# Order of the sync queue's DMAs: prefetch of the next group's mask, activations and context, the slot padding, and the streaming of expert W2 pieces

A Trainium2 kernel in raw Bass, reviewed for correctness before it was run.

## The reference

~~~python
import numpy as np
import jax
import jax.numpy as jnp
def _softmax(x, axis=-1):
    return jax.nn.softmax(x, axis=axis)
def _gelu(x):
    return jax.nn.gelu(x, approximate=True)
def _silu(x):
    return jax.nn.silu(x)
def _sigmoid(x):
    return jax.nn.sigmoid(x)
def _layernorm(x, axis=-1, eps=1e-05):
    m = jnp.mean(x, axis=axis, keepdims=True)
    v = jnp.var(x, axis=axis, keepdims=True)
    return (x - m) / jnp.sqrt(v + eps)
def _scatter_add(tgt, idx, src, axis=0):
    return tgt.at[idx].add(src)
def _segment_sum(src, seg, n):
    return jax.ops.segment_sum(src, seg, n)
kernel_name = 'mk_xattn_ffn_d1_seqx_r4_6858bc'
def setup_inputs(seed: int=0):
    np.random.seed(seed)
    _w = jnp.asarray
    def _rec_inputs():
        import jax
        import jax.numpy as jnp
        _rk = jax.random.key(seed)
        x = -0.0002928 + 1 * jax.random.normal(jax.random.fold_in(_rk, 1), (8, 256, 256), jnp.float32)
        _lenS = 256 - jax.random.randint(jax.random.fold_in(_rk, 7), (8,), 0, max(1, 256 // 4) + 1, jnp.int32)
        _lenS2 = 120 - jax.random.randint(jax.random.fold_in(_rk, 8), (8,), 0, max(1, 120 // 4) + 1, jnp.int32)
        _ctx_1024P = jax.random.normal(jax.random.fold_in(_rk, 11), (8, 16, 256), jnp.float32)
        _ctx_1024c = jax.random.dirichlet(jax.random.fold_in(_rk, 511), 0.3 * jnp.ones((16,), jnp.float32), (8, 120))
        _ctx_1024t = jnp.einsum('bsk,bkd->bsd', _ctx_1024c, _ctx_1024P)
        _ctx_1024t = _ctx_1024t * jax.lax.rsqrt(jnp.mean(jnp.square(_ctx_1024t)) + 1e-12) * 0.953939
        ctx_1024 = -1.39393e-06 + 0.999914 * (_ctx_1024t + 0.3 * jax.random.normal(jax.random.fold_in(_rk, 611), (8, 120, 256), jnp.float32))
        _validS = jnp.arange(256)[None, :] < _lenS[:, None]
        _validS2 = jnp.arange(120)[None, :] < _lenS2[:, None]
        _causal = jnp.tril(jnp.ones((256, 256), dtype=bool))
        mask_BxSxS2_bk1 = jnp.broadcast_to(_validS2[:, None, :], (8, 256, 120))
        return (x, ctx_1024, mask_BxSxS2_bk1)
    x, ctx_1024, mask_BxSxS2_bk1 = _rec_inputs()
    def _L0_xattn_setup():
        import jax, jax.numpy as jnp
        import numpy as np
        B, T, C = (2, 512, 256)
        H, DQK, DV = (16, 64, 64)
        def _split_heads(x, d):
            b, t, _ = x.shape
            return x.reshape(b, t, H, d).transpose(0, 2, 1, 3)
        key = jax.random.key(seed)
        ks = jax.random.split(key, 8)
        s = 0.03
        Q = jax.random.normal(ks[0], (B, T, C), jnp.float32)
        K = jax.random.normal(ks[1], (B, T, C), jnp.float32)
        V = jax.random.normal(ks[2], (B, T, C), jnp.float32)
        mask = jnp.broadcast_to(jnp.triu(jnp.ones((T, T), bool), 1), (B, T, T))
        Wq = jax.random.normal(ks[3], (C, H * DQK), jnp.float32) * s
        Wk = jax.random.normal(ks[4], (C, H * DQK), jnp.float32) * s
        Wv = jax.random.normal(ks[5], (C, H * DV), jnp.float32) * s
        Wo = jax.random.normal(ks[6], (H * DV, C), jnp.float32) * s
        bq = jnp.zeros((H * DQK,), jnp.float32)
        bk = jnp.zeros((H * DQK,), jnp.float32)
        bv = jnp.zeros((H * DV,), jnp.float32)
        bo = jnp.zeros((C,), jnp.float32)
        return {'Q': Q, 'K': K, 'V': V, 'mask': mask, 'Wq': Wq, 'bq': bq, 'Wk': Wk, 'bk': bk, 'Wv': Wv, 'bv': bv, 'Wo': Wo, 'bo': bo}
    _L0_xattn_all = _L0_xattn_setup()
    _L0_xattn_in = {k: v for k, v in _L0_xattn_all.items() if k in ('Wq', 'bq', 'Wk', 'bk', 'Wv', 'bv', 'Wo', 'bo')}
    del _L0_xattn_all
    def _L0_ffn_setup():
        import jax, jax.numpy as jnp
        import numpy as np
        B, S, H = (2, 512, 256)
        F = 1024
        E = 8
        TOP_K = 2
        SHARED_SCALE = 0.1
        EPS = 1e-09
        def _moe_forward(x3, Wg, W1, b1, W2, b2, Ws1, bs1, Ws2, bs2):
            b, s, h = x3.shape
            x = x3.reshape(-1, h)
            T = x.shape[0]
            logits = x @ Wg
            probs = jax.nn.softmax(logits, axis=-1)
            vals, idx = jax.lax.top_k(probs, TOP_K)
            weights = vals / (jnp.sum(vals, axis=-1, keepdims=True) + EPS)
            cw = jnp.zeros((T, E), dtype=x.dtype).at[jnp.arange(T)[:, None], idx].set(weights)
            hpre = jnp.einsum('th,ehf->tef', x, W1) + b1
            act = jax.nn.silu(hpre)
            y = jnp.einsum('tef,efh->teh', act, W2) + b2
            out = jnp.einsum('te,teh->th', cw, y)
            shared = jax.nn.silu(x @ Ws1 + bs1) @ Ws2 + bs2
            out = out + SHARED_SCALE * shared
            return out.reshape(b, s, h)
        key = jax.random.key(seed)
        ks = jax.random.split(key, 10)
        sc = 0.02
        return {'hidden_states': jax.random.normal(ks[0], (B, S, H), dtype=jnp.float32), 'Wg': jax.random.normal(ks[1], (H, E), dtype=jnp.float32) * sc, 'W1': jax.random.normal(ks[2], (E, H, F), dtype=jnp.float32) * sc, 'b1': jnp.zeros((E, F), dtype=jnp.float32), 'W2': jax.random.normal(ks[3], (E, F, H), dtype=jnp.float32) * sc, 'b2': jnp.zeros((E, H), dtype=jnp.float32), 'Ws1': jax.random.normal(ks[4], (H, F), dtype=jnp.float32) * sc, 'bs1': jnp.zeros((F,), dtype=jnp.float32), 'Ws2': jax.random.normal(ks[5], (F, H), dtype=jnp.float32) * sc, 'bs2': jnp.zeros((H,), dtype=jnp.float32)}
    _L0_ffn_all = _L0_ffn_setup()
    _L0_ffn_in = {k: v for k, v in _L0_ffn_all.items() if k in ('Wg', 'W1', 'b1', 'W2', 'b2', 'Ws1', 'bs1', 'Ws2', 'bs2')}
    del _L0_ffn_all
    return {'x': x, 'ctx_1024': ctx_1024, 'mask_BxSxS2_bk1': mask_BxSxS2_bk1, 'L0_xattn_Wq': _L0_xattn_in['Wq'], 'L0_xattn_bq': _L0_xattn_in['bq'], 'L0_xattn_Wk': _L0_xattn_in['Wk'], 'L0_xattn_bk': _L0_xattn_in['bk'], 'L0_xattn_Wv': _L0_xattn_in['Wv'], 'L0_xattn_bv': _L0_xattn_in['bv'], 'L0_xattn_Wo': _L0_xattn_in['Wo'], 'L0_xattn_bo': _L0_xattn_in['bo'], 'L0_ffn_Wg': _L0_ffn_in['Wg'], 'L0_ffn_W1': _L0_ffn_in['W1'], 'L0_ffn_b1': _L0_ffn_in['b1'], 'L0_ffn_W2': _L0_ffn_in['W2'], 'L0_ffn_b2': _L0_ffn_in['b2'], 'L0_ffn_Ws1': _L0_ffn_in['Ws1'], 'L0_ffn_bs1': _L0_ffn_in['bs1'], 'L0_ffn_Ws2': _L0_ffn_in['Ws2'], 'L0_ffn_bs2': _L0_ffn_in['bs2']}
def reference(x, ctx_1024, mask_BxSxS2_bk1, L0_xattn_Wq, L0_xattn_bq, L0_xattn_Wk, L0_xattn_bk, L0_xattn_Wv, L0_xattn_bv, L0_xattn_Wo, L0_xattn_bo, L0_ffn_Wg, L0_ffn_W1, L0_ffn_b1, L0_ffn_W2, L0_ffn_b2, L0_ffn_Ws1, L0_ffn_bs1, L0_ffn_Ws2, L0_ffn_bs2):
    import jax
    import jax.numpy as jnp
    def _L0_xattn_ref(Q, K, V, mask, Wq, bq, Wk, bk, Wv, bv, Wo, bo):
        import jax, jax.numpy as jnp
        import numpy as np
        B, T, C = (2, 512, 256)
        H, DQK, DV = (16, 64, 64)
        def _split_heads(x, d):
            b, t, _ = x.shape
            return x.reshape(b, t, H, d).transpose(0, 2, 1, 3)
        q = _split_heads(Q @ Wq + bq, DQK)
        k = _split_heads(K @ Wk + bk, DQK)
        v = _split_heads(V @ Wv + bv, DV)
        scores = jnp.einsum('bhqd,bhkd->bhqk', q, k) / jnp.sqrt(jnp.float32(DQK))
        scores = jnp.where(mask[:, None, :, :], -jnp.inf, scores)
        weights = jax.nn.softmax(scores, axis=-1)
        attn = jnp.einsum('bhqk,bhkd->bhqd', weights, v)
        out = attn.transpose(0, 2, 1, 3).reshape(Q.shape[0], Q.shape[1], H * DV)
        return out @ Wo + bo
    def _L0_ffn_ref(hidden_states, Wg, W1, b1, W2, b2, Ws1, bs1, Ws2, bs2):
        import jax, jax.numpy as jnp
        import numpy as np
        B, S, H = (2, 512, 256)
        F = 1024
        E = 8
        TOP_K = 2
        SHARED_SCALE = 0.1
        EPS = 1e-09
        def _moe_forward(x3, Wg, W1, b1, W2, b2, Ws1, bs1, Ws2, bs2):
            b, s, h = x3.shape
            x = x3.reshape(-1, h)
            T = x.shape[0]
            logits = x @ Wg
            probs = jax.nn.softmax(logits, axis=-1)
            vals, idx = jax.lax.top_k(probs, TOP_K)
            weights = vals / (jnp.sum(vals, axis=-1, keepdims=True) + EPS)
            cw = jnp.zeros((T, E), dtype=x.dtype).at[jnp.arange(T)[:, None], idx].set(weights)
            hpre = jnp.einsum('th,ehf->tef', x, W1) + b1
            act = jax.nn.silu(hpre)
            y = jnp.einsum('tef,efh->teh', act, W2) + b2
            out = jnp.einsum('te,teh->th', cw, y)
            shared = jax.nn.silu(x @ Ws1 + bs1) @ Ws2 + bs2
            out = out + SHARED_SCALE * shared
            return out.reshape(b, s, h)
        return _moe_forward(hidden_states, Wg, W1, b1, W2, b2, Ws1, bs1, Ws2, bs2)
    x = x + _L0_xattn_ref(_layernorm(x, axis=-1), ctx_1024, ctx_1024, mask_BxSxS2_bk1, L0_xattn_Wq, L0_xattn_bq, L0_xattn_Wk, L0_xattn_bk, L0_xattn_Wv, L0_xattn_bv, L0_xattn_Wo, L0_xattn_bo)
    x = x + _L0_ffn_ref(_layernorm(x, axis=-1), L0_ffn_Wg, L0_ffn_W1, L0_ffn_b1, L0_ffn_W2, L0_ffn_b2, L0_ffn_Ws1, L0_ffn_bs1, L0_ffn_Ws2, L0_ffn_bs2)
    return x
_drawn_inputs = setup_inputs
def setup_inputs(seed=0):
    import zlib
    import numpy as np
    out = dict(_drawn_inputs(seed))
    spreads = {'L0_xattn_bq': (0.0, 0.61),
     'L0_xattn_bk': (0.0, 0.8),
     'L0_xattn_bv': (0.0, 0.1),
     'L0_xattn_bo': (0.0, 0.1),
     'L0_ffn_b1': (0.0, 0.334),
     'L0_ffn_b2': (0.0, 0.1),
     'L0_ffn_bs1': (0.0, 0.8),
     'L0_ffn_bs2': (0.0, 0.8)}
    factors = {'L0_ffn_Ws1': 5.721, 'L0_ffn_Ws2': 5.41}
    for name, (base, spread) in spreads.items():
        noise = np.random.default_rng([zlib.crc32(name.encode()), seed]).standard_normal(out[name].shape)
        drawn = base * np.exp(spread * noise) if base else spread * noise
        out[name] = jnp.asarray(drawn.astype(out[name].dtype))
    for name, factor in factors.items():
        out[name] = (out[name] * factor).astype(out[name].dtype)
    return out
~~~

## The kernel before

This version deadlocked:

~~~text
DeadlockException: Deadlock detected!
simulate(): machine quiescent with 27 timeline(s) still parked — deadlock:
  core 0 I-1277: parked on SemWait { wait: SyncWait { sync_type: semaphore, id: 108, ant_name: Some("xg_in"), wait_mode: sem_ge_imm, wait_value: Some(32), wait_reg: None }, receive_overhead_ns: 7 }
  core 0 I-1278: parked on DeviceAcquire { device: Engine { engine: DVE, component: WAIT_STAGE }, role: OTHER, parts: DeviceParts { mask: 65535, mode: 0 } }
  core 0 I-1280: parked on DeviceAcquire { device: Engine { engine: DVE, component: WAIT_STAGE }, role: OTHER, parts: DeviceParts { mask: 65535, mode: 0 } }
  core 0 I-4136: parked on DeviceAcquire { device: Engine { engine: Activation, component: WAIT_STAGE }, role: OTHER, parts: DeviceParts { mask: 65535, mode: 0 } }
  core 0 I-4136: parked on SemWait { wait: SyncWait { sync_type: semaphore, id: 138, ant_name: Some("mx"), wait_mode: sem_ge_imm, wait_value: Some(9), wait_reg: None }, receive_overhead_ns: 8 }
  core 0 I-4137: parked on DeviceAcquire { device: Engine { engine: Activation, component: WAIT_STAGE }, role: OTHER, parts: DeviceParts { mask: 65535, mode: 0 } }
  core 0 I-4138: parked on DeviceAcquire { device: Engine { engine: Activation, component: WAIT_STAGE }, role: OTHER, parts: DeviceParts { mask: 65535, mode: 0 } }
  core 0 I-4139: parked on DeviceAcquire { device: Engine { engine: Activation, component: WAIT_STAGE }, role: OTHER, parts: DeviceParts { mask: 65535, mode: 0 } }
[cut]
~~~

Parts that the change does not touch are left out, as marked.

~~~python
import concourse.bass as bass
from concourse import mybir
from contextlib import ExitStack
F32 = mybir.dt.float32
F32R = mybir.dt.float32r
BF16 = mybir.dt.bfloat16
I32 = mybir.dt.int32
U32 = mybir.dt.uint32
U8 = mybir.dt.uint8
ALU = mybir.AluOpType
ACT = mybir.ActivationFunctionType
AX = mybir.AxisListType
def xattn_moe_kernel(nc, x, ctx_in, mask, wq, bq, wk, bk, wv, bv, wo, bo,
                     wg, w1, b1, w2, b2, ws1, bs1, ws2, bs2, out):
    B, S, C = x.shape
    SK = ctx_in.shape[1]
    HD = wq.shape[1]
    D = 64
    P = 128
    KC = C // P
    PAIRS = HD // P
    TILES = B * S // P
    GB = 2
    G = B // GB
    GT = TILES // G
    QT = S // P
    GW = GT * P
    N = G * PAIRS
    EPS = 1e-5
    SHARED = 0.1
    SCALE = D ** -0.5
    NE = wg.shape[1]
    F = w1.shape[2]
    NF = F // P
    TE = TILES * NE
    NBLK = 2 * TILES + NE - 1
    NOBODY = B * S
    ROW = C + 9
    MASKED = -1e30
    U = 4
    XU = 6
    WCOLS = KC * HD
    HALF = HD // 2
    NBIAS = 3 * PAIRS + NF + NE * NF
    es = ExitStack()
    with es:
        def sem(name):
            return es.enter_context(nc.semaphore(name))
        def sb(name, shape, dt, stack=es):
            return stack.enter_context(nc.sbuf_tensor(name, shape, dt))
# ... lines 51 to 53 left out
        r = ExitStack()
        xrows = sb("xrows", [P, TILES, ROW], F32, r)
        r.close()
        hh_hi = sb("hh_hi", [P, 2, NF, P], F32R)
        hh_lo = sb("hh_lo", [P, 2, NF, P], F32R)
        _xr = sb("xrows_rest", [P, TILES * ROW - 4 * NF * P], F32)
        w = ExitStack()
        wv_lo, wv_hi = sb("wv_lo", [P, WCOLS], F32R, w), sb("wv_hi", [P, WCOLS], F32R, w)
# ... lines 62 to 72 left out
        xT_lo = sb("xT_lo", [P, KC, GW], F32R)
        xg = sb("xg", [P, GT, C], F32)
        bias_t = sb("bias_t", [P, NBIAS], F32)
        brows = sb("brows", [NBIAS, P], F32)
        bo_bc = sb("bo_bc", [P, C], F32)
        bs2_bc = sb("bs2_bc", [P, C], F32)
        padrow = sb("padrow", [P, ROW], F32)
        startsi = sb("startsi", [P, NE], I32)
        ebi = sb("ebi", [P, 2, NBLK], I32)
        lg = sb("lg", [P, TILES, NE], F32)
        wg_raw = sb("wg_raw", [P, KC, NE], F32)
# ... lines 84 to 96 left out
        onesb = sb("onesb", [P, P], BF16)
        iotas = sb("iotas", [P, NE + TILES + NBLK], I32)
        ones8 = sb("ones8", [P, NE], F32)
        reset = sb("reset", [P, NE, TILES], F32)
        CW = 512
        NPIECES = NE * NF * C // CW
        W2_AT = [{0: 0, 1: 0, 4: 0, 5: 0, 6: 0, 12: 2, 20: 2, 26: 2}.get(n, 0 if n > 27 else 2 if n % PAIRS in (0, 7) else 1) for n in range(N)]
        assert sum(W2_AT) == NPIECES
        w2s = nc.dram_tensor("w2s", (2 * NE * P, NF * C), F32, kind="Internal").ap()
        slots = nc.dram_tensor("slots", (NBLK * P, ROW), F32, kind="Internal").ap()
        z = ExitStack()
        zg_hi = sb("zg_hi", [P, G - 1, KC, GW], F32R, z)
        zg_lo = sb("zg_lo", [P, G - 1, KC, GW], F32R, z)
        a = ExitStack()
        ctxb = sb("ctxb", [SK, GB, C], F32, a)
        masku = sb("masku", [P, GT, SK], U8, a)
        maskb = sb("maskb", [P, GT, SK], BF16, a)
        cT_hi = sb("cT_hi", [P, KC, GB * SK], F32R, a)
        cT_lo = sb("cT_lo", [P, KC, GB * SK], F32R, a)
        vals = sb("vals", [SK, GB, HD], F32, a)
        qh = sb("qh", [P, 2, GW], F32, a)
        kh = sb("kh", [P, 2, GB * SK], F32, a)
        pT = sb("pT", [SK, 2, GT, P], F32, a)
        pr = sb("pr", [P, 2, 2, GT, SK], F32, a)
        a.close()
        z.close()
        zs = ExitStack()
        zs_front = sb("zs_front", [P, (2 * (G - 1) - 1) * KC * GW], F32, zs)
        praw = sb("praw", [P, 2, CW], F32, zs)
        zs.close()
        zm = ExitStack()
        hbT = sb("hbT", [P, 2, NF, P], F32, zm)
        b2_bc = sb("b2_bc", [P, NE, C], F32, zm)
        xsT = sb("xsT", [P, 2, KC, P], F32, zm)
        yb = sb("yb", [P, 2, C], F32, zm)
        yw = sb("yw", [P, 2, C], F32, zm)
        b1_col = sb("b1_col", [P, 2, NF], F32, zm)
        zrest = sb("zrest", [P, 2 * (G - 1) * KC * GW - 2 * NF * P - NE * C - 2 * KC * P - 4 * C - 2 * NF], F32, zm)
        am = ExitStack()
        xs = sb("xs", [P, XU, ROW], F32, am)
        rt = {n: sb("rt_" + n, [P, TILES, NE], F32, am) for n in ("d", "p", "eq", "oh1", "oh2", "p2", "tmp")}
        rm = {n: sb("rm_" + n, [P, TILES], F32, am) for n in ("m", "sum", "rs", "m1", "t1", "m2", "t2", "den", "rden", "w1", "w2", "p1", "p2")}
        assign = sb("assign", [P, NE, TILES], BF16, am)
        inc = sb("inc", [P, NE, TILES], F32, am)
        pos = sb("pos", [P, NE, TILES], F32, am)
        falling = sb("falling", [P, NE], F32, am)
        blockno = sb("blockno", [P, NBLK], F32, am)
        cnti = sb("cnti", [P, NE], I32, am)
        blocks = sb("blocks", [P, NE], F32, am)
        ends = sb("ends", [P, NE], F32, am)
        starts = sb("starts", [P, NE], F32, am)
        cmpb = sb("cmpb", [P, NBLK, NE - 1], F32, am)
        ebf = sb("ebf", [P, NBLK], F32, am)
        place = sb("place", [P, 2, TILES], I32, am)
        nop = sb("nop", [P, 1], F32, am)
        am.close()
        zm.close()
        ps = ExitStack()
        def pb(name):
            return ps.enter_context(nc.psum_tensor(name, [P, 512], F32))
        bank_q, bank_k, bank_m, bank_o = pb("bank_q"), pb("bank_k"), pb("bank_m"), pb("bank_o")
        bank_s = [pb("bank_s0"), pb("bank_s1")]
        bank_t = [pb("bank_t0"), pb("bank_t1")]
        ps.close()
        bank_d = [bank_q, bank_k, bank_t[0], bank_t[1]]
        bank_h, bank_x, bank_y = bank_s, bank_o, bank_m
        names = """pad padded ve brow_in b_t biased bo_in bq_s xg_in mask_in ctx_in w_hi w_lo w_lo_pool wg_in wg_s bs2_in bs2_s const zeros iot
                   ln1 xbo xt ct xt_hi xt_lo ct_hi ct_lo vp v_act v_dve mb qk_q qk_k q_s k_s
                   sc mx ex rc nrm tp pt pv a_hi a_lo wo_d x2 ln2 dv_st dv_ag dv_rs
                   ztp z_hi z_lo lgt lgc xb2 ws1_in ws2_in ws1_hi ws1_lo ws2_hi ws2_lo hp silu h_hi h_lo_pool h_lo_dve yp ysum outst
                   rexp rdve rpre scat placed ebready b2in we_in we_ready xsT_p xsT_c g1 b1_c hsilu hh_hi_s hh_lo_s p_in p_hi p_lo p_hi_out p_lo_out g2 yadd yw_s added nopped""".split()
        s = {n: sem(n) for n in names}
        wraw_in = [sem(f"wraw_in{i}") for i in range(7)]
        w1_in = [sem(f"w1_in{i}") for i in range(U)]
        xs_in = [sem(f"xs_in{i}") for i in range(XU)]
        x_v = x.rearrange("b (t p) c -> p (b t) c", p=P)
        m_v = mask.rearrange("b (t p) k -> p (b t) k", p=P)
        ctx_v = ctx_in.rearrange("b k c -> k b c")
        out_f = out.rearrange("b s c -> (b s) c")
        out_v = out.rearrange("b (t p) c -> p (b t) c", p=P)
        rows_v = lambda w: w.rearrange("(k p) n -> p k n", p=P)
        halves = lambda t, h: t[:, :].rearrange("p (k n) -> p k n", k=KC)[:, :, h * HALF:(h + 1) * HALF]
        PIECES = []
        for name, h in (("k", 0), ("q", 0), ("v", 0), ("v", 1), ("q", 1), ("k", 1)):
            src, homes = {"q": (wq, (wq_raw, wq_lo, wq_hi)), "k": (wk, (wk_raw, wk_lo, wk_hi)), "v": (wv, (wv_raw, wv_lo, wv_hi))}[name]
            PIECES.append((rows_v(src)[:, :, h * HALF:(h + 1) * HALF],) + tuple(halves(t, h) for t in homes))
        PIECES.append((rows_v(wo),) + tuple(t[:, :].rearrange("p (k n) -> p k n", n=C) for t in (wo_raw, wo_lo, wo_hi)))
        cols = lambda t, n: t[:, :].rearrange("p (k n) -> p k n", n=n)
        w1_home = [t[:, :].rearrange("p (k f) -> p k f", k=KC) for t in (wq_raw, w1b1, wo_raw, w1b3)]
        hT_hi, hT_lo = aT_hi, aT_lo
        w2_hi, w2_lo = (v[:, :, :].rearrange("p a n -> p (a n)").rearrange("p (r f c) -> p r f c", r=2, f=NF) for v in (aT_hi, aT_lo))
        ph, pl = zg_hi[:, G - 2, :, :], zg_lo[:, G - 2, :, :]
        NP = NF * C // CW
        w2_cols = lambda half, c: w2s[(half * NE + c // NP) * P:(half * NE + c // NP + 1) * P, c % NP * CW:(c % NP + 1) * CW]
        sh = xg[:, :, :].rearrange("p t c -> p (t c)").rearrange("p (r n) -> p r n", r=2)
        bqk = bias_t[:, 0:3 * PAIRS].rearrange("p (i a) -> p i a", i=3)
        bs1c = bias_t[:, 3 * PAIRS:3 * PAIRS + NF]
        b1_all = bias_t[:, 3 * PAIRS + NF:].rearrange("p (e f) -> p e f", e=NE)
        def x_banks(g):
            return bank_q, bank_k if g else bank_o
        def zT(lo, g):
            if g == G - 1:
                return xT_lo if lo else xT_hi
            return (zg_lo if lo else zg_hi)[:, g, :, :]
        def three(o, st, mo, first, last):
            nc.tensor.matmul(o, st(0), mo(0), start=first, stop=False)
            nc.tensor.matmul(o, st(0), mo(1), start=False, stop=False)
            return nc.tensor.matmul(o, st(1), mo(0), start=False, stop=last)
        def ln2_stat(g):
            return 2 * g + 2 if g < G - 1 else 2 * G - 1
        def ln1_stat(g):
            return 2 * g - 1 if g else 0
        def z_pairs(g):
            return (3, 4, 5) if g + 1 < G - 1 else (5, 6, 7)
        POOL_LO = NF + NF // 2
        def wait_h_lo(eng, n):
            if n < POOL_LO:
                eng.wait_ge(s["h_lo_pool"], n + 1)
            else:
                eng.wait_ge(s["h_lo_dve"], n - POOL_LO + 1)
        at_assign, at_exp = [], []
        with nc.Block() as block:
            @block.sync
            def _(sp):
                def load_piece(i):
                    src, raw, _, _ = PIECES[i]
                    sp.dma_start(raw, src).then_inc(wraw_in[i], 16)
                def load_expert(e):
                    for half, home in enumerate((w2_hi, w2_lo)):
                        sp.dma_start(home[:, e % 2, :, :].bitcast(F32), w2s[(half * NE + e) * P:(half * NE + e + 1) * P, :]
                                     .rearrange("p (f c) -> p f c", f=NF)).then_inc(s["we_in"], 16)
                def load_raw(c):
                    if c >= 2:
                        sp.wait_ge(s["p_lo_out"], 16 * (c - 1))
                    q = CW // C * (c % NP)
                    sp.dma_start(praw[:, c % 2, :].rearrange("p (k n) -> p k n", n=C),
                                 w2[c // NP].rearrange("(k p) n -> p k n", p=P)[:, q:q + CW // C, :]).then_inc(s["p_in"], 16)
                def store_halves(c):
                    sp.wait_ge(s["p_hi"], c + 1)
                    sp.dma_start(w2_cols(0, c), ph[:, c % 2, :].bitcast(F32)).then_inc(s["p_hi_out"], 16)
                    sp.wait_ge(s["p_lo"], c + 1)
                    sp.dma_start(w2_cols(1, c), pl[:, c % 2, :].bitcast(F32)).then_inc(s["p_lo_out"], 16)
                def store(g):
                    sp.wait_ge(s["ysum"], GT * (g + 1))
                    sp.dma_start(out_v[:, g * GT:(g + 1) * GT, :], xall[:, g * GT:(g + 1) * GT, :]).then_inc(s["outst"], 16)
                sp.dma_start(xg[:, :, :], x_v[:, 0:GT, :]).then_inc(s["xg_in"], 16)
                sp.dma_start(ctxb[:, :, :], ctx_v[:, 0:GB, :]).then_inc(s["ctx_in"], 16)
                for i in range(2):
                    load_piece(i)
                sp.dma_start(masku[:, :, :], m_v[:, 0:GT, :]).then_inc(s["mask_in"], 16)
                for i in range(2, 7):
                    load_piece(i)
                for c in range(2):
                    load_raw(c)
                for n in range(N):
                    for c in range(sum(W2_AT[:n]), sum(W2_AT[:n + 1])):
                        store_halves(c)
                        if c + 2 < NPIECES:
                            load_raw(c + 2)
                    g = (n + 1) // PAIRS
                    if n % PAIRS == PAIRS - 1 and g < G:
                        sp.wait_ge(s["mb"], g)
                        sp.dma_start(masku[:, :, :], m_v[:, g * GT:(g + 1) * GT, :]).then_inc(s["mask_in"], 16)
                        sp.wait_ge(s["xt"], g * KC)
                        sp.wait_ge(s["xbo"], 2 * g)
                        sp.dma_start(xg[:, :, :], x_v[:, g * GT:(g + 1) * GT, :]).then_inc(s["xg_in"], 16)
                        sp.wait_ge(s["ct"], g)
                        sp.dma_start(ctxb[:, :, :], ctx_v[:, g * GB:(g + 1) * GB, :]).then_inc(s["ctx_in"], 16)
                        if g == 1:
                            sp.wait_ge(s["pad"], 2)
                            sp.dma_start(slots.rearrange("(b p) n -> p b n", p=P), padrow[:, :].rearrange("p (a n) -> p a n", a=1)
                                         .broadcast_to([P, NBLK, ROW])).then_inc(s["padded"], 16)
                sp.wait_ge(s["vp"], 4 * G)
                sp.dma_start(cols(wv_raw, F), rows_v(ws1)).then_inc(s["ws1_in"], 16)
                sp.wait_ge(s["qk_k"], N)
                sp.dma_start(cols(wk_raw, C), rows_v(ws2)).then_inc(s["ws2_in"], 16)
                store(0)
                sp.wait_ge(s["ebready"], 1)
                for i in range(3):
                    e = sp.value_load(ebi[0:1, 0, i:i + 1], min_val=0, max_val=NE - 1)
                    sp.dma_start(w1_home[i], w1[bass.ds(e, 1), :, :].rearrange("a (k p) n -> p (a k) n", p=P)).then_inc(w1_in[i], 16)
                store(1)
                sp.wait_ge(s["hp"], 3 * NF)
                sp.dma_start(b2_bc[:, :, :], b2.rearrange("(a e) c -> a e c", a=1).broadcast_to([P, NE, C])).then_inc(s["b2in"], 16)
                store(2)
                sp.wait_ge(s["scat"], 2 * TILES * 16)
                for i in range(3):
                    sp.dma_start(xs[:, i, :], slots[i * P:(i + 1) * P, :]).then_inc(xs_in[i], 16)
                sp.wait_ge(s["yp"], G * GT)
                sp.wait_ge(s["p_hi_out"], 16 * NPIECES)
                sp.wait_ge(s["p_lo_out"], 16 * NPIECES)
                for e in range(2):
                    load_expert(e)
                store(3)
                for e in range(NE):
                    if e >= 2:
                        sp.wait_ge(s["g2"], 1 + sp.value_load(startsi[0:1, e - 1:e], min_val=0, max_val=NBLK))
                        load_expert(e)
                    sp.wait_ge(s["we_in"], 32 * (e + 1))
                    sp.sem_inc(s["we_ready"], 1)
                sp.wait_ge(s["outst"], 16 * G)
            @block.gpsimd
            def _(pool):
                pool.dma_start(bo_bc[:, :], bo.rearrange("(a n) -> a n", a=1).broadcast_to([P, C])).then_inc(s["bo_in"], 16)
                pool.dma_start(bs2_bc[:, :], bs2.rearrange("(a n) -> a n", a=1).broadcast_to([P, C])).then_inc(s["bs2_in"], 16)
                def rsqrt(stat):
                    pool.wait_ge(s["dv_ag"], stat * GT + GT)
                    nc.gpsimd.tensor_tensor(vareps[:, :], mv[:, :, 1], epst[:, :], ALU.add).then_inc(s["ve"], 1)
                    pool.wait_ge(s["ve"], stat + 1)
                    nc.gpsimd.tensor_tensor(rstd[:, :], vareps[:, :], mhalf[:, :], ALU.pow).then_inc(s["dv_rs"], 1)
                def add_row(dst, src, row, done):
                    nc.gpsimd.tensor_tensor(dst, src, row[:, :].rearrange("p (a c) -> p a c", a=1).broadcast_to([P, 2, C]),
                                            ALU.add).then_inc(s[done], 1)
                def add_bo(g, h):
                    add_row(xall[:, g * GT + 2 * h:g * GT + 2 * h + 2, :], xg[:, 2 * h:2 * h + 2, :], bo_bc, "xbo")
                def add_bs2(g, h):
                    pool.wait_ge(s["ln2"], GT * (g + 1))
                    xa = xall[:, g * GT + 2 * h:g * GT + 2 * h + 2, :]
                    add_row(xa, xa, bs2_bc, "xb2")
                def piece_lo(i, part=slice(None)):
                    pool.wait_ge(s["w_hi"], i + 1 + (part.start or 0) // 2)
                    raw, low, high = (v[:, part, :] for v in PIECES[i][1:])
                    nc.gpsimd.tensor_tensor(low, raw, high.bitcast(F32), ALU.subtract).then_inc(s["w_lo_pool"], 1)
                def scale(n):
                    for h in range(2):
                        pool.wait_ge(s["rc"], 2 * n + h + 1)
                        pt = pr[:, n % 2, h, :, :]
                        nc.gpsimd.tensor_tensor(pt, pt, rsum[:, n % 2, h, :].rearrange("p (t a) -> p t a", a=1).broadcast_to([P, GT, SK]),
                                                ALU.mult).then_inc(s["nrm"], 1)
                def split_piece(c):
                    pool.wait_ge(s["p_in"], 16 * (c + 1))
                    if c >= 2:
                        pool.wait_ge(s["p_hi_out"], 16 * (c - 1))
                    nc.gpsimd.tensor_copy(ph[:, c % 2, :], praw[:, c % 2, :]).then_inc(s["p_hi"], 1)
                    pool.wait_ge(s["p_hi"], c + 1)
                    nc.gpsimd.tensor_tensor(pl[:, c % 2, :], praw[:, c % 2, :], ph[:, c % 2, :].bitcast(F32), ALU.subtract).then_inc(s["p_lo"], 1)
                def shared_lo(name, raw, low, high, c):
                    pool.wait_ge(s[name + "_hi"], c + 1)
                    q = slice(c * 512, (c + 1) * 512)
                    nc.gpsimd.tensor_tensor(low[:, q], raw[:, q], high[:, q].bitcast(F32), ALU.subtract).then_inc(s[name + "_lo"], 1)
                nc.gpsimd.memset(mhalf[:, :], -0.5).then_inc(s["zeros"], 1)
                nc.gpsimd.memset(epst[:, :], EPS).then_inc(s["zeros"], 1)
                nc.gpsimd.memset(ident[:, :], 0.0).then_inc(s["zeros"], 1)
                nc.gpsimd.memset(identb[:, :], 0.0).then_inc(s["zeros"], 1)
                pool.wait_ge(s["zeros"], 4)
                for m in (ident, identb):
                    nc.gpsimd.affine_select(out=m[:, :], in_=m[:, :], compare_op=ALU.not_equal, fill=1.0, base=0,
                                            pattern=[[-1, P]], channel_multiplier=1).then_inc(s["const"], 1)
                rsqrt(0)
                piece_lo(0)
                pool.wait_ge(s["bo_in"], 16)
                pool.wait_ge(s["xg_in"], 16)
                for h in range(2):
                    add_bo(0, h)
                for i in (4, 5):
                    piece_lo(i)
                nc.gpsimd.iota(iotas[:, 0:NE], pattern=[[-1, NE]], base=NE, channel_multiplier=0).then_inc(s["iot"], 1)
                nc.gpsimd.iota(iotas[:, NE:NE + TILES], pattern=[[P, TILES]], base=0, channel_multiplier=1).then_inc(s["iot"], 1)
                nc.gpsimd.iota(iotas[:, NE + TILES:], pattern=[[1, NBLK]], base=0, channel_multiplier=0).then_inc(s["iot"], 1)
                nc.gpsimd.memset(onesb[:, :], 1.0).then_inc(s["iot"], 1)
                nc.gpsimd.memset(ones8[:, :], 1.0).then_inc(s["iot"], 1)
                nc.gpsimd.memset(reset[:, :, :], 1.0).then_inc(s["iot"], 1)
                nc.gpsimd.memset(padrow[:, :], 0.0).then_inc(s["pad"], 1)
                pool.wait_ge(s["iot"], 6)
                nc.gpsimd.affine_select(out=below[:, :], in_=onesb[:, :], compare_op=ALU.is_gt, fill=0.0, base=0,
                                        pattern=[[1, P]], channel_multiplier=-1).then_inc(s["iot"], 1)
                nc.gpsimd.memset(reset[:, :, 0:1], 0.0).then_inc(s["iot"], 1)
                pool.wait_ge(s["pad"], 1)
                nc.gpsimd.memset(padrow[:, C:C + 1].bitcast(I32), NOBODY).then_inc(s["pad"], 1)
                for n in range(N):
                    g, p = n // PAIRS, n % PAIRS
                    scale(n)
                    if n in (1, 4, 5, 6):
                        c = (1, 4, 5, 6).index(n)
                        piece_lo(6, slice(2 * c, 2 * c + 2))
                    if n == 2:
                        pool.wait_ge(s["bs2_s"], 1)
                    if g and p == 1:
                        rsqrt(ln2_stat(g - 1))
                    if g + 1 < G and p in (2, 3):
                        pool.wait_ge(s["xg_in"], 16 * (g + 2))
                        add_bo(g + 1, p - 2)
                    if g + 1 < G and p == 4:
                        rsqrt(ln1_stat(g + 1))
                    if g and p in ((5, 6) if g + 1 < G else (3, 4)):
                        add_bs2(g - 1, p - (5 if g + 1 < G else 3))
                    if g + 1 == G and 2 <= p < 6:
                        shared_lo("ws1", wv_raw, wv_lo, wv_hi, p - 2)
                    for c in range(sum(W2_AT[:n]), sum(W2_AT[:n + 1])):
                        split_piece(c)
                for c in range(4):
                    shared_lo("ws2", wk_raw, wk_lo, wk_hi, c)
                rsqrt(ln2_stat(G - 1))
                def hidden_lo(n):
                    pool.wait_ge(s["h_hi"], n + 1)
                    nc.gpsimd.tensor_tensor(hT_lo[:, n % NF, :], sh[:, n % 2, :], hT_hi[:, n % NF, :].bitcast(F32),
                                            ALU.subtract).then_inc(s["h_lo_pool"], 1)
                hidden_lo(0)
                hidden_lo(1)
                for h in range(2):
                    add_bs2(G - 1, h)
                for n in range(2, POOL_LO):
                    hidden_lo(n)
                pool.wait_ge(s["placed"], 1)
                pool.wait_ge(s["padded"], 16)
                for t in range(TILES):
                    for c in range(2):
                        nc.gpsimd.indirect_dma_start(
                            out=slots, out_offset=bass.IndirectOffsetOnAxis(ap=place[:, c, t:t + 1].bitcast(U32), axis=0),
                            in_=xrows[:, t, :], in_offset=None).then_inc(s["scat"], 16)
                nc.gpsimd.memset(nop[:, :], 0.0).then_inc(s["nopped"], 1)
                last_token = pool.to_reg(B * S - 1)
                pool.wait_ge(s["outst"], 16 * G)
                for i in range(NBLK):
                    pool.wait_ge(s["yw_s"], i + 1)
                    if i:
# ... lines 413 to 415 left out
                    nc.gpsimd.indirect_dma_start(
                        out=out_f, out_offset=bass.IndirectOffsetOnAxis(ap=xs[:, i % XU, C:C + 1].bitcast(U32), axis=0),
                        in_=yw[:, i % 2, :], in_offset=None, bounds_check=last_token, oob_is_err=False,
                        compute_op=ALU.add).then_inc(s["added"], 16)
                pool.wait_ge(s["added"], 16 * NBLK)
            @block.vector
            def _(dve):
# ... lines 423 to 439 left out
                def add_mask(g):
                    if g:
                        dve.wait_ge(s["sc"], g * PAIRS)
                    dve.wait_ge(s["mask_in"], 16 * (g + 1))
                    nc.vector.tensor_scalar(maskb[:, :, :], masku[:, :, :],
                                            MASKED, None, ALU.mult).then_inc(s["mb"], 1)
                def x_turned(g):
                    for k in range(KC):
# ... lines 448 to 450 left out
                def c_turned(g):
                    dve.wait_ge(s["ct_hi"], g + 1)
                    nc.vector.tensor_tensor(cT_lo[:, :, :].rearrange("p k n -> p (k n)"), bank_m[:, 0:KC * GB * SK],
                                            cT_hi[:, :, :].bitcast(F32).rearrange("p k n -> p (k n)"),
                                            ALU.subtract).then_inc(s["ct_lo"], 1)
# ... lines 456 to 458 left out
                def k_out(n):
                    dve.wait_ge(s["qk_k"], n + 1)
                    if n >= 2:
                        dve.wait_ge(s["sc"], n - 1)
                    nc.vector.tensor_scalar(kh[:, n % 2, :], bank_k[:, 0:GB * SK], bqk[:, 1, n % PAIRS:n % PAIRS + 1], None,
                                            ALU.add).then_inc(s["k_s"], 1)
                def maxima(n):
# ... lines 466 to 483 left out
                def residual(g, h):
                    dve.wait_ge(s["wo_d"], 2 * g + h + 1)
                    dve.wait_ge(s["xbo"], 2 * g + 2)
                    xa = xall[:, g * GT + 2 * h:g * GT + 2 * h + 2, :]
                    nc.vector.tensor_tensor(xa, (bank_m, bank_o)[h][:, :].rearrange("p (t c) -> p t c", t=2), xa,
                                            ALU.add).then_inc(s["x2"], 1)
                def z_lo(g, k, bank):
                    dve.wait_ge(s["z_hi"], g * KC + k + 1)
                    nc.vector.tensor_tensor(zT(1, g)[:, k, :], bank[:, :], zT(0, g)[:, k, :].bitcast(F32), ALU.subtract).then_inc(s["z_lo"], 1)
                x_tile = lambda t: xg[:, t, :]
                def ln2_sums(g, tiles):
                    dve.wait_ge(s["x2"], 2 * g + tiles[-1] // 2 + 1)
                    sums(lambda t: xall[:, g * GT + t, :], tiles)
                def ln2(g):
                    normalize(lambda t: xall[:, g * GT + t, :], "ln2", ln2_stat(g), lambda t: xrows[:, g * GT + t, 0:C])
                dve.wait_ge(s["xg_in"], 16)
                sums(x_tile, range(GT))
                statistics(0)
# ... lines 502 to 510 left out
                for n in range(N):
# ... lines 512 to 553 left out
                    if g + 1 < G and p == 3:
                        dve.wait_ge(s["xg_in"], 16 * (g + 2))
                        sums(x_tile, range(2))
                    if g + 1 < G and p == 4:
                        sums(x_tile, range(2, GT))
                        statistics(ln1_stat(g + 1))
                    if g + 1 < G and p == 5:
                        dve.wait_ge(s["xbo"], 2 * (g + 2))
                        normalize(x_tile, "ln1", ln1_stat(g + 1), x_tile)
                    if g + 1 < G and p == PAIRS - 2:
# ... lines 564 to 573 left out
                def over(v, n):
                    return v.rearrange("p (t a) -> p t a", a=1).broadcast_to([P, v.shape[1], n])
                dve.wait_ge(s["pv"], N)
                dve.wait_ge(s["iot"], 8)
# ... lines 578 to 596 left out
                link(nc.vector.tensor_tensor(rt["p"][:, :, :], rt["p"][:, :, :], over(rm["rs"][:, :], NE), ALU.mult))
                fall = falling[:, :].rearrange("p (a e) -> p a e", a=1).broadcast_to([P, TILES, NE])
                def pick(prob, m, t, oh):
                    link(nc.vector.tensor_reduce(m, prob, AX.X, ALU.max))
# ... lines 601 to 638 left out
                link(nc.vector.tensor_tensor(cmpb[:, :, :], over(blockno[:, :], NE - 1),
                                             starts[:, 1:NE].rearrange("p (a e) -> p a e", a=1).broadcast_to([P, NBLK, NE - 1]), ALU.is_ge))
                link(nc.vector.tensor_reduce(ebf[:, :], cmpb[:, :, :], AX.X, ALU.add))
                link(nc.vector.tensor_copy(ebi[:, 0, :], ebf[:, :]))
# ... lines 643 to 675 left out
                dve.wait_ge(s["b2in"], 16)
                for i in range(NBLK):
                    if i + 1 < NBLK:
                        inner_lo(i + 1)
                    e = dve.value_load(ebi[0:1, 0, i:i + 1], min_val=0, max_val=NE - 1)
# ... lines 681 to 686 left out
                    nc.vector.tensor_scalar(yw[:, i % 2, :], yb[:, i % 2, :], xs[:, i % XU, bass.ds(e + (C + 1), 1)], None,
                                            ALU.mult).then_inc(s["yw_s"], 1)
                    if i + 2 < NBLK:
                        bias(i + 2)
            @block.scalar
            def _(act):
# ... lines 693 to 702 left out
                def x_turned(g):
                    for k in range(KC):
                        act.wait_ge(s["xt"], g * KC + k + 1)
                        nc.scalar.activation(xT_hi[:, k, :], x_banks(g)[k][:, :], ACT.Copy).then_inc(s["xt_hi"], 1)
                def c_turned(g):
                    act.wait_ge(s["ct"], g + 1)
                    nc.scalar.activation(cT_hi[:, :, :], bank_m[:, 0:KC * GB * SK], ACT.Copy).then_inc(s["ct_hi"], 1)
                def values(g, h):
                    act.wait_ge(s["vp"], 4 * g + 2 * h + 1)
# ... lines 712 to 806 left out
                def load(i):
                    if i >= XU:
                        act.wait_ge(s["added"], 16 * (i - XU + 1))
                    act.dma_start(xs[:, i % XU, :], slots[i * P:(i + 1) * P, :]).then_inc(xs_in[i % XU], 16)
                    e = act.value_load(ebi[0:1, 0, i:i + 1], min_val=0, max_val=NE - 1)
                    act.dma_start(w1_home[i % U], w1[bass.ds(e, 1), :, :].rearrange("a (k p) n -> p (a k) n", p=P)).then_inc(w1_in[i % U], 16)
# ... lines 813 to 829 left out
                rows_t(1)
                for i in range(NBLK):
                    if i + 1 < NBLK:
                        silu(i + 1)
                    if i + 2 < NBLK:
                        rows_t(i + 2)
                    if i + 3 < NBLK:
                        load(i + 3)
            @block.tensor
            def _(pe):
                def turn_rows(g):
# ... lines 841 to 844 left out
                    for k in range(KC):
                        for t in range(GT):
                            src = xg[:, t, k * P:(k + 1) * P] if g else xrows[:, t, k * P:(k + 1) * P]
                            last = nc.tensor.transpose(x_banks(g)[k][:, t * P:(t + 1) * P], src, ident[:, :])
                        last.then_inc(s["xt"], 1)
                def turn_context(g):
                    pe.wait_ge(s["ctx_in"], 16 * (g + 1))
                    if g >= 2:
                        pe.wait_ge(s["lgc"], g - 1)
                    for k in range(KC):
                        for b in range(GB):
                            o = (k * GB + b) * SK
                            last = nc.tensor.transpose(bank_m[:, o:o + SK], ctxb[:, b, k * P:(k + 1) * P], ident[0:SK, 0:SK])
                    last.then_inc(s["ct"], 1)
                def warm(times):
                    for _ in range(times):
# ... lines 861 to 887 left out
                def key(n):
# ... lines 889 to 897 left out
                    for k in range(KC):
                        last = three(bank_k[:, 0:GB * SK], lambda lo: cols(wk_lo if lo else wk_hi, HD)[:, k, p * P:(p + 1) * P],
                                     lambda lo: (cT_lo if lo else cT_hi)[:, k, :], k == 0, k == KC - 1)
                    last.then_inc(s["qk_k"], 1)
# ... lines 902 to 904 left out
                def scores(n):
                    pe.wait_ge(s["q_s"], n + 1)
                    pe.wait_ge(s["k_s"], n + 1)
                    if n % PAIRS == 0:
                        pe.wait_ge(s["mb"], n // PAIRS + 1)
                    for h in range(2):
                        if n:
# ... lines 912 to 930 left out
                def attend(n):
# ... lines 932 to 938 left out
                    if p == 0 and g:
                        pe.wait_ge(s["x2"], 2 * g)
                    for b in range(GB):
                        for h in range(2):
                            c = (2 * p + h) * D
# ... lines 944 to 985 left out
                for n in range(N):
# ... lines 987 to 989 left out
                    if n == 0:
                        qk(1)
                        for h in range(2):
                            for b in range(GB):
                                project_values(0, h, b)
                    if n:
# ... lines 996 to 1014 left out
                    if p == 0 and g:
                        for b in range(GB):
                            project_values(g, 1, b)
                        project_out(g - 1)
# ... lines 1019 to 1100 left out
                rows_t(1)
                for i in range(NBLK):
                    if i + 1 < NBLK:
                        expert_up(i + 1)
                    if i + 2 < NBLK:
                        rows_t(i + 2)
                    expert_down(i)
_INS = ['x', 'ctx_1024', 'mask_BxSxS2_bk1'] + ['L0_xattn_' + n for n in ('Wq', 'bq', 'Wk', 'bk', 'Wv', 'bv', 'Wo', 'bo')] \
    + ['L0_ffn_' + n for n in ('Wg', 'W1', 'b1', 'W2', 'b2', 'Ws1', 'bs1', 'Ws2', 'bs2')]
def kernel(**inputs):
# ... lines 1111 to 1116 left out
    for name in _INS:
        a = _np.ascontiguousarray(inputs[name])
        arrays[f"in_{name}"] = a
        args.append(nc.dram_tensor(f"in_{name}", a.shape, _mybir.dt.from_np(a.dtype), kind="ExternalInput").ap())
    shape = inputs['x'].shape
    out = nc.dram_tensor("out_dram", shape, _mybir.dt.float32, kind="ExternalOutput").ap()
# ... lines 1123 to 1126 left out
~~~

## The change

The sync queue should fetch each group's mask, x rows and context before the engines of the preceding group ask for them. The loads are gathered in a helper `next_group(g)`. It is called for group 1 before the pair loop and for group g+2 at the end of group g, so that W2 piece stores later in the queue no longer stand in front of a load the pool and vector engines need. The fill of `slots` with padding rows moves ahead of the loop as well.

~~~diff
--- before.py
+++ after.py
@@ -245,28 +245,29 @@
                     load_piece(i)
                 sp.dma_start(masku[:, :, :], m_v[:, 0:GT, :]).then_inc(s["mask_in"], 16)
                 for i in range(2, 7):
                     load_piece(i)
+                def next_group(g):
+                    sp.wait_ge(s["mb"], g)
+                    sp.dma_start(masku[:, :, :], m_v[:, g * GT:(g + 1) * GT, :]).then_inc(s["mask_in"], 16)
+                    sp.wait_ge(s["xt"], g * KC)
+                    sp.wait_ge(s["xbo"], 2 * g)
+                    sp.dma_start(xg[:, :, :], x_v[:, g * GT:(g + 1) * GT, :]).then_inc(s["xg_in"], 16)
+                    sp.wait_ge(s["ct"], g)
+                    sp.dma_start(ctxb[:, :, :], ctx_v[:, g * GB:(g + 1) * GB, :]).then_inc(s["ctx_in"], 16)
+                next_group(1)
                 for c in range(2):
                     load_raw(c)
+                sp.wait_ge(s["pad"], 2)
+                sp.dma_start(slots.rearrange("(b p) n -> p b n", p=P), padrow[:, :].rearrange("p (a n) -> p a n", a=1)
+                             .broadcast_to([P, NBLK, ROW])).then_inc(s["padded"], 16)
                 for n in range(N):
                     for c in range(sum(W2_AT[:n]), sum(W2_AT[:n + 1])):
                         store_halves(c)
                         if c + 2 < NPIECES:
                             load_raw(c + 2)
-                    g = (n + 1) // PAIRS
-                    if n % PAIRS == PAIRS - 1 and g < G:
-                        sp.wait_ge(s["mb"], g)
-                        sp.dma_start(masku[:, :, :], m_v[:, g * GT:(g + 1) * GT, :]).then_inc(s["mask_in"], 16)
-                        sp.wait_ge(s["xt"], g * KC)
-                        sp.wait_ge(s["xbo"], 2 * g)
-                        sp.dma_start(xg[:, :, :], x_v[:, g * GT:(g + 1) * GT, :]).then_inc(s["xg_in"], 16)
-                        sp.wait_ge(s["ct"], g)
-                        sp.dma_start(ctxb[:, :, :], ctx_v[:, g * GB:(g + 1) * GB, :]).then_inc(s["ctx_in"], 16)
-                        if g == 1:
-                            sp.wait_ge(s["pad"], 2)
-                            sp.dma_start(slots.rearrange("(b p) n -> p b n", p=P), padrow[:, :].rearrange("p (a n) -> p a n", a=1)
-                                         .broadcast_to([P, NBLK, ROW])).then_inc(s["padded"], 16)
+                    if n % PAIRS == PAIRS - 1 and n // PAIRS + 2 < G:
+                        next_group(n // PAIRS + 2)
                 sp.wait_ge(s["vp"], 4 * G)
                 sp.dma_start(cols(wv_raw, F), rows_v(ws1)).then_inc(s["ws1_in"], 16)
                 sp.wait_ge(s["qk_k"], N)
                 sp.dma_start(cols(wk_raw, C), rows_v(ws2)).then_inc(s["ws2_in"], 16)
~~~

## The check

The check is the build for the chip, then a run in the instruction-level simulator with its race detector on. The run must end, and the outputs must be finite and agree with the reference within bounds. The ways it can end:

A. it passes
B. a data race: two accesses to the same memory (SBUF, PSUM or DRAM) that nothing orders, a PSUM bank conflict among them
C. a semaphore race: a wait that different increments can meet, or an increment or clear that is not ordered with a wait and can change what the wait sees
D. deadlock or hang: instructions wait on each other for ever, whether the build finds the cycle, the simulator stops, or the run times out
E. NaN or inf turns up in an output or on the way
F. wrong values: finite, but they differ from the reference by more than the check allows
G. a read of memory that was never written or still holds another tile's data, or an access out of bounds
H. the build refuses the kernel: no space, an operand or instruction that the hardware rules do not allow, or a check of the builder such as low-precision accumulation
I. the chip stops the program with an error

## The review, before the run

**Constants.** PAIRS = 8, G = 4, N = 32, NPIECES = 32. `W2_AT` gives 4 pieces in pairs 0–7, 11 in 8–15 and 11 in 16–23. Pairs 24, 25, 26 and 27 then take 2, 1, 2 and 1. The total is 32, so the assert holds.

**The old cycle.** The pool waits at pair 2 for `xg_in` 32, and DVE waits for it at pair 3. SP held that load behind `store_halves` of pairs 2, 3 and 7. `next_group(1)` now stands before the loop. It needs `mb` 1, `xt` 2, `xbo` 2 and `ct` 1, all from start-up work whose DMAs are already issued. This cycle is gone.

**Groups 2 and 3.** `next_group(2)` follows pair 7 and needs `mb` 2, `xt` 4, `xbo` 4 and `ct` 2. The pool first wants `xg_in` 48 at pair 10. `next_group(3)` follows pair 15, and the pool wants `xg_in` 64 at pair 18. The guard `n // PAIRS + 2 < G` stops there. Counts agree with every visible wait.

**Reuse of buffers.**
- `xg` is overwritten only after `xt` (transposes, which follow the normalisation) and `xbo` (pool reads). Safe.
- `masku` is guarded by `mb` and `ctxb` by `ct`. Safe.
- `padrow` is complete at `pad` 2, and the pool reaches both memsets before its pair loop. `slots` is scattered to only after `padded` 16. Safe.
- `praw` and `pl` are the same bytes (offset 5120 of the z region). The subtraction is elementwise in place, and `load_raw(c)` waits `p_lo_out` 16*(c-1). Safe.
- `w2s` is read only after both store counts reach 16*NPIECES. Safe.

**Shared DMA semaphores.** `load_raw(0)` and `load_raw(1)` are in flight together on `p_in`, while the pool waits for 16. The Trainium skill's DMA page says such a wait can be met by a mix of both transfers' increments. `p_lo_out` and `we_in` have the same form. The change does not introduce this, but it is a real weakness.

**SP against the pool in the last group: the least trustworthy place.** SP loads the shared weights only after the whole loop: `sp.dma_start(cols(wv_raw, F), rows_v(ws1)).then_inc(s["ws1_in"], 16)`. To get there it must finish `store_halves` for every piece, including pairs 26 and 27. Pieces 0–25 belong to pairs 0–23, pieces 26 and 27 to pair 24, and piece 28 to pair 25. Pieces 29 and 30 belong to pair 26, and piece 31 to pair 27.

At pair 26 (g = 3, p = 2) the pool runs, in program order:
1. `scale(26)`.
2. `shared_lo("ws1", wv_raw, wv_lo, wv_hi, p - 2)`, which waits `ws1_hi` >= 1.
3. Only then `split_piece(29)` and `split_piece(30)`.

`ws1_hi` marks the high part of the weights loaded into `wv_raw`. Its producer is in lines not shown, but it must follow `ws1_in`, whose only visible increment is the SP load above.

SP at pair 26 stands at `sp.wait_ge(s["p_hi"], c + 1)` with c = 29, so it needs 30. The pool has posted 29 (pieces 0–28) and cannot post the next before `ws1_hi`. SP cannot issue the ws1 load before `p_hi` 30. That closes a cycle: pool → `ws1_hi` → `ws1_in` → SP → `p_hi` 30 → pool. Both queues run in order, so timing cannot open it. The remaining engines then starve, and `nrm` stops after pair 26.

This is the same pattern as the old cycle, a load queued behind stores that need a later pool step. The edit moved the x, mask and context loads but left the ws1 load behind the last piece stores. The repair is to issue the ws1 load inside the SP loop, after `vp` reaches 4*G and before pair 26's stores. Alternatively no pieces should be scheduled from pair 26 on.

**Numerics and shapes.** The change alters no operand shape, dtype or arithmetic.

Chances: A 3%, B 2%, C 4%, D 88%, E 0.5%, F 1%, G 0.5%, H 0.5%, I 0.5%.
Forecast: D.

## The result

The version failed with a semaphore race.

~~~text
SemaphoreRace: Pool (I-503) waits for semaphore $189 p_in >= 16, which can be met by SP (I-69) (incremented it to 16) and also by SP (I-70) (incremented it to 32): on hardware the wait may pass after either.
~~~

## The repair

A later version passed the same check. Against the failing version:

~~~diff
--- before.py
+++ after.py
@@ -158,19 +158,19 @@
         bank_s = [pb("bank_s0"), pb("bank_s1")]
         bank_t = [pb("bank_t0"), pb("bank_t1")]
         ps.close()
         bank_d = [bank_q, bank_k, bank_t[0], bank_t[1]]
         bank_h, bank_x, bank_y = bank_s, bank_o, bank_m
         names = """pad padded ve brow_in b_t biased bo_in bq_s xg_in mask_in ctx_in w_hi w_lo w_lo_pool wg_in wg_s bs2_in bs2_s const zeros iot
                    ln1 xbo xt ct xt_hi xt_lo ct_hi ct_lo vp v_act v_dve mb qk_q qk_k q_s k_s
                    sc mx ex rc nrm tp pt pv a_hi a_lo wo_d x2 ln2 dv_st dv_ag dv_rs
                    ztp z_hi z_lo lgt lgc xb2 ws1_in ws2_in ws1_hi ws1_lo ws2_hi ws2_lo hp silu h_hi h_lo_pool h_lo_dve yp ysum outst
-                   rexp rdve rpre scat placed ebready b2in we_in we_ready xsT_p xsT_c g1 b1_c hsilu hh_hi_s hh_lo_s p_in p_hi p_lo p_hi_out p_lo_out g2 yadd yw_s added nopped""".split()
+                   rexp rdve rpre scat placed ebready b2in we_in0 we_in1 we_ready xsT_p xsT_c g1 b1_c hsilu hh_hi_s hh_lo_s p_in0 p_in1 p_hi p_lo p_hi_out p_lo_out g2 yadd yw_s added nopped""".split()
         s = {n: sem(n) for n in names}
         wraw_in = [sem(f"wraw_in{i}") for i in range(7)]
         w1_in = [sem(f"w1_in{i}") for i in range(U)]
         xs_in = [sem(f"xs_in{i}") for i in range(XU)]
         x_v = x.rearrange("b (t p) c -> p (b t) c", p=P)
         m_v = mask.rearrange("b (t p) k -> p (b t) k", p=P)
         ctx_v = ctx_in.rearrange("b k c -> k b c")
         out_f = out.rearrange("b s c -> (b s) c")
         out_v = out.rearrange("b (t p) c -> p (b t) c", p=P)
@@ -218,25 +218,25 @@
         with nc.Block() as block:
             @block.sync
             def _(sp):
                 def load_piece(i):
                     src, raw, _, _ = PIECES[i]
                     sp.dma_start(raw, src).then_inc(wraw_in[i], 16)
                 def load_expert(e):
                     for half, home in enumerate((w2_hi, w2_lo)):
                         sp.dma_start(home[:, e % 2, :, :].bitcast(F32), w2s[(half * NE + e) * P:(half * NE + e + 1) * P, :]
-                                     .rearrange("p (f c) -> p f c", f=NF)).then_inc(s["we_in"], 16)
+                                     .rearrange("p (f c) -> p f c", f=NF)).then_inc(s[("we_in0", "we_in1")[e % 2]], 16)
                 def load_raw(c):
                     if c >= 2:
                         sp.wait_ge(s["p_lo_out"], 16 * (c - 1))
                     q = CW // C * (c % NP)
                     sp.dma_start(praw[:, c % 2, :].rearrange("p (k n) -> p k n", n=C),
-                                 w2[c // NP].rearrange("(k p) n -> p k n", p=P)[:, q:q + CW // C, :]).then_inc(s["p_in"], 16)
+                                 w2[c // NP].rearrange("(k p) n -> p k n", p=P)[:, q:q + CW // C, :]).then_inc(s[("p_in0", "p_in1")[c % 2]], 16)
                 def store_halves(c):
                     sp.wait_ge(s["p_hi"], c + 1)
                     sp.dma_start(w2_cols(0, c), ph[:, c % 2, :].bitcast(F32)).then_inc(s["p_hi_out"], 16)
                     sp.wait_ge(s["p_lo"], c + 1)
                     sp.dma_start(w2_cols(1, c), pl[:, c % 2, :].bitcast(F32)).then_inc(s["p_lo_out"], 16)
                 def store(g):
                     sp.wait_ge(s["ysum"], GT * (g + 1))
                     sp.dma_start(out_v[:, g * GT:(g + 1) * GT, :], xall[:, g * GT:(g + 1) * GT, :]).then_inc(s["outst"], 16)
                 sp.dma_start(xg[:, :, :], x_v[:, 0:GT, :]).then_inc(s["xg_in"], 16)
@@ -261,20 +261,21 @@
                 sp.dma_start(slots.rearrange("(b p) n -> p b n", p=P), padrow[:, :].rearrange("p (a n) -> p a n", a=1)
                              .broadcast_to([P, NBLK, ROW])).then_inc(s["padded"], 16)
                 for n in range(N):
                     for c in range(sum(W2_AT[:n]), sum(W2_AT[:n + 1])):
                         store_halves(c)
                         if c + 2 < NPIECES:
                             load_raw(c + 2)
                     if n % PAIRS == PAIRS - 1 and n // PAIRS + 2 < G:
                         next_group(n // PAIRS + 2)
-                sp.wait_ge(s["vp"], 4 * G)
-                sp.dma_start(cols(wv_raw, F), rows_v(ws1)).then_inc(s["ws1_in"], 16)
+                    if n == N - PAIRS:
+                        sp.wait_ge(s["vp"], 4 * G)
+                        sp.dma_start(cols(wv_raw, F), rows_v(ws1)).then_inc(s["ws1_in"], 16)
                 sp.wait_ge(s["qk_k"], N)
                 sp.dma_start(cols(wk_raw, C), rows_v(ws2)).then_inc(s["ws2_in"], 16)
                 store(0)
                 sp.wait_ge(s["ebready"], 1)
                 for i in range(3):
                     e = sp.value_load(ebi[0:1, 0, i:i + 1], min_val=0, max_val=NE - 1)
                     sp.dma_start(w1_home[i], w1[bass.ds(e, 1), :, :].rearrange("a (k p) n -> p (a k) n", p=P)).then_inc(w1_in[i], 16)
                 store(1)
                 sp.wait_ge(s["hp"], 3 * NF)
@@ -287,19 +288,19 @@
                 sp.wait_ge(s["p_hi_out"], 16 * NPIECES)
                 sp.wait_ge(s["p_lo_out"], 16 * NPIECES)
                 for e in range(2):
                     load_expert(e)
                 store(3)
                 for e in range(NE):
                     if e >= 2:
                         sp.wait_ge(s["g2"], 1 + sp.value_load(startsi[0:1, e - 1:e], min_val=0, max_val=NBLK))
                         load_expert(e)
-                    sp.wait_ge(s["we_in"], 32 * (e + 1))
+                    sp.wait_ge(s[("we_in0", "we_in1")[e % 2]], 32 * (e // 2 + 1))
                     sp.sem_inc(s["we_ready"], 1)
                 sp.wait_ge(s["outst"], 16 * G)
             @block.gpsimd
             def _(pool):
                 pool.dma_start(bo_bc[:, :], bo.rearrange("(a n) -> a n", a=1).broadcast_to([P, C])).then_inc(s["bo_in"], 16)
                 pool.dma_start(bs2_bc[:, :], bs2.rearrange("(a n) -> a n", a=1).broadcast_to([P, C])).then_inc(s["bs2_in"], 16)
                 def rsqrt(stat):
                     pool.wait_ge(s["dv_ag"], stat * GT + GT)
                     nc.gpsimd.tensor_tensor(vareps[:, :], mv[:, :, 1], epst[:, :], ALU.add).then_inc(s["ve"], 1)
@@ -319,19 +320,19 @@
                     raw, low, high = (v[:, part, :] for v in PIECES[i][1:])
                     nc.gpsimd.tensor_tensor(low, raw, high.bitcast(F32), ALU.subtract).then_inc(s["w_lo_pool"], 1)
                 def scale(n):
                     for h in range(2):
                         pool.wait_ge(s["rc"], 2 * n + h + 1)
                         pt = pr[:, n % 2, h, :, :]
                         nc.gpsimd.tensor_tensor(pt, pt, rsum[:, n % 2, h, :].rearrange("p (t a) -> p t a", a=1).broadcast_to([P, GT, SK]),
                                                 ALU.mult).then_inc(s["nrm"], 1)
                 def split_piece(c):
-                    pool.wait_ge(s["p_in"], 16 * (c + 1))
+                    pool.wait_ge(s[("p_in0", "p_in1")[c % 2]], 16 * (c // 2 + 1))
                     if c >= 2:
                         pool.wait_ge(s["p_hi_out"], 16 * (c - 1))
                     nc.gpsimd.tensor_copy(ph[:, c % 2, :], praw[:, c % 2, :]).then_inc(s["p_hi"], 1)
                     pool.wait_ge(s["p_hi"], c + 1)
                     nc.gpsimd.tensor_tensor(pl[:, c % 2, :], praw[:, c % 2, :], ph[:, c % 2, :].bitcast(F32), ALU.subtract).then_inc(s["p_lo"], 1)
                 def shared_lo(name, raw, low, high, c):
                     pool.wait_ge(s[name + "_hi"], c + 1)
                     q = slice(c * 512, (c + 1) * 512)
                     nc.gpsimd.tensor_tensor(low[:, q], raw[:, q], high[:, q].bitcast(F32), ALU.subtract).then_inc(s[name + "_lo"], 1)
~~~

## Which parts matter

Each of these was run through the same check:

- only the part of the repair at lines 270 to 271 (from `sp.wait_ge(s["vp"], 4 * G)`) of the failing version: failed with a semaphore race, as before
- the repair without its part at lines 270 to 271 (from `sp.wait_ge(s["vp"], 4 * G)`) of the failing version: deadlocked ("DeadlockException: Deadlock detected! / simulate(): machine quiescent with 35 timeline(s) still parked — deadlock: /   core 0 I-1867: parked on SemWait { wait: SyncWait { sync_type: semaphore, id: 139, ant_name: Some("ex"), wait_mode: sem_ge_imm, wait_value: Some(55), wait_reg: None }, receive_overhead_ns: 7 }")

## Why

**The fault.** The sync queue opens the stream of W2 pieces with `for c in range(2):` / `load_raw(c)`. For c < 2, `load_raw` has no wait, so two DMAs go out back to back. Both end in `.then_inc(s["p_in"], 16)`. The pool waits per piece in `split_piece`: `pool.wait_ge(s["p_in"], 16 * (c + 1))`.

The wait for 16 is that of c = 0. `W2_AT` gives pairs 0 and 1 no piece, so `split_piece(0)` stands in pair 2. The first two increments of `p_in` are those of `load_raw(0)` and `load_raw(1)`. They are the 16 by I-69 and the 32 by I-70 in the message. Nothing makes the second load wait until the first has landed or the pool has passed its wait. A value of at least 16 therefore does not identify piece 0.

Later in the stream, `load_raw(c + 2)` waits for the low store of piece c.

**Why this change exposes it.** These lines are identical in the version before. There, in code order, the pool in pair 2 stands at `pool.wait_ge(s["xg_in"], 16 * (g + 2))` ahead of `split_piece(0)`. The sync queue could issue that load only after the stores of pairs 0 to 7. The old deadlock thus stopped the pool short of the `p_in` wait. With `next_group(1)` ahead of the loop, the pool gets there.

**The cure.** The repair splits `p_in` into `p_in0` and `p_in1` by `c % 2`, in `load_raw` and in `split_piece`, with the wait `16 * (c // 2 + 1)`. Loads c and c + 2 share a counter, and `load_raw(c + 2)` waits for the low store of piece c. That store comes after the pool's wait for piece c, so each counter has at most one load in flight. This orders the events and does not merely quiet the checker.

`we_in` is split in the same way. Experts 0 and 1 are both loaded before the wait for 32, so increments of expert 1 could fill the count for expert 0. No run separates that part from the `p_in` part.

**What the part runs decide.** Only the moved `ws1` load (lines 270 to 271): semaphore race as before. Everything but that move: no race is reported, and the run deadlocks. The semaphore split therefore removes the reported fault. The `ws1` move has nothing to do with it and removes a second, later fault.

In code order, the sync queue stands in pair 26 at `sp.wait_ge(s["p_hi"], c + 1)` for piece 29, ahead of the `ws1` load after the loop. The pool in pair 26 stands at `shared_lo("ws1", ...)`, ahead of `split_piece(29)`. The sync queue waits for the pool's copy of piece 29. The pool waits for `ws1_hi`, whose producer is not printed but presumably needs that load. The parked `ex` wait for 55 fits engines starved around pair 27 if `ex`, whose increments are not printed, rises twice per pair as `rc` does, but the printed line does not show the cycle itself.

**Not settled.** `p_hi_out` and `p_lo_out` stay single counters in the passing version. For `p_lo_out` the code shows why: `load_raw(c + 2)` waits for the full count before the next low store, and the last stores are awaited only as a total. Why `p_hi_out` is accepted is not shown. A split of `p_in` alone, with the `ws1` move: not run.

## On a chip

Yes, it can do harm: the Trainium skill's DMA page says a DMA's 16 increments arrive separately, and that two DMAs in flight on one semaphore can satisfy a wait before the earlier one has fully landed, with stale data observed on trn2. Here the pool could split a partly stale `praw` half, and wrong W2 halves would then go to `w2s` with no error. No chip run of this kernel is shown.

## The review in hindsight

The review named the cause and chose another letter. It wrote that `load_raw(0)` and `load_raw(1)` "are in flight together on `p_in`, while the pool waits for 16", and then set it aside: "The change does not introduce this, but it is a real weakness." It gave C 4% and D 88%.

Two things went unchecked in that step. First, the lines were set aside because the change did not introduce them, although the earlier run had not accepted them. In the old version the pool's `xg_in` wait of pair 2 stands before `split_piece(0)`, so the `p_in` wait had never been reached. Second, the two faults were not put in order. The `p_in` wait comes in pair 2 and the `ws1` cycle in pair 26, and the race detector is part of the check.

The statement that `p_lo_out` has "the same form" is wrong. `sp.wait_ge(s["p_lo_out"], 16 * (c - 1))` keeps one low store in flight until the last pieces, and those are awaited only as a total.

The deadlock analysis holds up: the repair without the moved `ws1` load deadlocks, and the proposed place for that load matches the repair. It was a real fault, but the second one.

## What to carry to other kernels

When a change removes a deadlock, recheck the unchanged lines behind it: the earlier run never got that far and says nothing about them. Wherever two DMAs can be in flight on one semaphore and a wait asks for less than their total, use one semaphore per buffer slot, and check that a slot's next load is issued only after the wait for its last one and after the last read of the slot. When several faults are found, place them along the program: here the check reported the one reached first.
